# A change to a kernel

A Trainium2 kernel in raw Bass. Each change is traced through the code before it is run; then its result is given, and at the end why.

## The inputs

From the reference program:

~~~python
kernel_name = 'mk_seq_preln_d4_jaxref_r8_8ac91a'
~~~

The reference program's inputs, by name, type and shape:

~~~text
L0_attn_x: float32 [1, 2048, 128]
L0_attn_ln1_g: float32 [128]
L0_attn_ln1_b: float32 [128]
L0_attn_in_proj_w: float32 [128, 512]
L0_attn_conv_w: float32 [256, 1, 4]
L0_attn_conv_b: float32 [256]
L0_attn_x_proj_w: float32 [256, 40]
L0_attn_dt_proj_w: float32 [8, 256]
L0_attn_dt_proj_b: float32 [256]
L0_attn_A_log: float32 [256, 16]
L0_attn_D: float32 [256]
L0_attn_out_proj_w: float32 [256, 128]
L0_attn_ln2_g: float32 [128]
L0_attn_ln2_b: float32 [128]
L0_attn_ffn_w1: float32 [128, 512]
L0_attn_ffn_b1: float32 [512]
L0_attn_ffn_w2: float32 [512, 128]
L0_attn_ffn_b2: float32 [128]
L0_ffn_gate_w: float32 [128, 8]
L0_ffn_gate_b: float32 [8]
L0_ffn_w1: float32 [8, 128, 512]
L0_ffn_b1: float32 [8, 512]
L0_ffn_w2: float32 [8, 512, 128]
L0_ffn_b2: float32 [8, 128]
L1_attn_Wq: float32 [128, 128]
L1_attn_bq: float32 [128]
L1_attn_Wk: float32 [128, 128]
L1_attn_bk: float32 [128]
L1_attn_Wv: float32 [128, 128]
L1_attn_bv: float32 [128]
L1_attn_gamma: float32 [1]
L1_ffn_router_w: float32 [8, 128]
L1_ffn_w_gate: float32 [8, 128, 512]
L1_ffn_w_up: float32 [8, 128, 512]
L1_ffn_w_down: float32 [8, 512, 128]
L2_attn_Wq: float32 [128, 128]
L2_attn_bq: float32 [128]
L2_attn_Wk: float32 [128, 128]
L2_attn_bk: float32 [128]
L2_attn_Wv: float32 [128, 128]
L2_attn_bv: float32 [128]
L2_attn_Wo: float32 [128, 128]
L2_attn_bo: float32 [128]
L2_ffn_gate_w: float32 [128, 8]
L2_ffn_gate_b: float32 [8]
L2_ffn_w1: float32 [8, 128, 128]
L2_ffn_b1: float32 [8, 128]
L2_ffn_w2: float32 [8, 128, 128]
L2_ffn_b2: float32 [8, 128]
L2_ffn_w3: float32 [8, 128, 128]
L2_ffn_b3: float32 [8, 128]
L3_attn_w_qkv: float32 [128, 384]
L3_attn_w_o: float32 [128, 128]
L3_ffn_w1_w: float32 [512, 128]
L3_ffn_w1_s: float32 [512]
L3_ffn_w2_w: float32 [512, 128]
L3_ffn_w2_s: float32 [512]
L3_ffn_h1_w: float32 [512, 512]
L3_ffn_h1_s: float32 [512]
L3_ffn_h2_w: float32 [512, 512]
L3_ffn_h2_s: float32 [512]
L3_ffn_w3_w: float32 [128, 512]
L3_ffn_w3_s: float32 [128]
~~~

## The kernel

This version passes the check below. Parts that the changes do not touch are left out, as marked.

~~~python
from contextlib import ExitStack
import concourse.bass as bass
from concourse import mybir
F32 = mybir.dt.float32
BF16 = mybir.dt.bfloat16
U32 = mybir.dt.uint32
ALU = mybir.AluOpType
ACT = mybir.ActivationFunctionType
AX = mybir.AxisListType
ENGINE = mybir.EngineType
EVERY_ENGINE = [ENGINE.PE, ENGINE.Activation, ENGINE.Pool, ENGINE.DVE, ENGINE.SP]
P = 128
CT = 4
CW = CT * P
# ... lines 15 to 18 left out
class Core:
    def __init__(self, nc, ctx, t):
        self.nc, self.ctx, self.t = nc, ctx, t
        self.N = t["x"].shape[0]
        self.T = self.N // P
        self.C = self.T // CT
        self.E = t["moe0_gate_w"].shape[1]
        self.L = 0
        self.bank = [ctx.enter_context(nc.psum_tensor(f"bank{i}", [P, 512], F32)) for i in range(8)]
        self.X = self.sb("X", [P, self.T, P])
        self.xnT = self.sb("xnT", [P, self.N])
# ... lines 30 to 36 left out
        self.ident = self.sb("ident", [P, P])
# ... lines 38 to 49 left out
        self.ln_ev = self.sem("ln_ev")
        ROWS = (self.E * self.T + self.E) * P
        self.REGION, self.ROW = self.N, P + 2
        self.tri = self.sb("tri", [P, P], BF16)
        self.onesb = self.sb("onesb", [P, P], BF16)
        self.each = self.sb("each", [P, self.E])
        self.first_row = self.sb("first_row", [P, self.E])
        self.step = self.sb("step", [P, max(self.T, self.E + 2 * self.T)])
        self.token = self.sb("token", [P, 2, self.T], U32)
        self.blank = self.sb("blank", [P, 2 * self.E, self.ROW])
        self.slots = {n: nc.dram_tensor(f"{n}_slots", [ROWS, self.ROW], F32).ap() for n in ("moe0", "moe1")}
        self.answers = {n: nc.dram_tensor(f"{n}_answers", [2 * self.N + 2 * self.E * P, P], F32).ap()
                        for n in ("moe0", "moe1")}
# ... lines 63 to 66 left out
    def fill(self, sp):
        sp.wait_ge(self.made_blank, 1)
        E, REGION = self.E, self.REGION
# ... lines 70 to 75 left out
    def sb(self, name, shape, dt=F32, ctx=None):
        return (ctx or self.ctx).enter_context(self.nc.sbuf_tensor(name, shape, dt))
    def sem(self, name):
        handle = self.nc.alloc_semaphore(name=name)
        self.part_sems.append(handle)
        return handle
# ... lines 82 to 88 left out
    def norm_stats(self, h, X=None):
        v = self.nc.vector
        X = self.X if X is None else X
        tiles, done = self.sweeps[h], self.Q + h + 1
# ... lines 93 to 102 left out
    def norm_rows(self, L0, c, X=None, keep=None):
        v = self.nc.vector
        X = self.X if X is None else X
        if c < 2:
            v.wait_ge(self.ln_rs, self.Q + c + 1)
        if L0 + c >= 2 and keep is None:
            v.wait_ge(self.ln_tr, L0 + c - 1)
        for i in range(CT):
            n = c * CT + i
            dst = self.xn[:, (L0 + c) % 2, i, :] if keep is None else keep[:, n, 0:P]
            last = v.tensor_scalar(dst, X[:, n, :], self.meanvar[:, n, 0:1],
                                   self.rstd[:, n:n + 1], ALU.subtract, ALU.mult)
        last.then_inc(self.ln_xn, 1)
    def norm_vector(self, L0, X=None, keep=None):
        for h in range(len(self.sweeps)):
            self.norm_stats(h, X)
        for c in range(self.C):
            self.norm_rows(L0, c, X, keep)
    def norm_pow(self, h):
        tiles = self.sweeps[h]
# ... lines 123 to 129 left out
    def norm_tensor(self, L, bank=None, kept=None):
        pe = self.nc.tensor
        pe.wait_ge(self.ln_xn, L + 1)
        behind = 0 if bank is not None else 1
        if L > behind:
            pe.wait_ge(self.ln_ev, L - behind)
        dst = self.norm_bank(L) if bank is None else bank
        for i in range(CT):
            last = pe.transpose(dst[:, i * P:(i + 1) * P], self.xn[:, L % 2, i, :] if kept is None else kept[:, i, 0:P],
                                self.ident[:])
        last.then_inc(self.ln_tr, 1)
    def norm_bank(self, L):
        return self.bank[6 + L % 2]
    def norm_scalar(self, L, dst):
        self.nc.scalar.wait_ge(self.ln_tr, L + 1)
        self.nc.scalar.activation(dst, self.norm_bank(L)[:], ACT.Copy).then_inc(self.ln_ev, 1)
# ... lines 146 to 148 left out
def mamba(k):
    nc, t, N, C, T = k.nc, k.t, k.N, k.C, k.T
# ... lines 151 to 153 left out
    R = t["dt_proj_w"].shape[0]
    FB = t["ffn_w1"].shape[1] // P
    KC = t["conv_wT"].shape[0]
    PAD = KC - 1
    BC = 2 * NS
    assert H == 2 and BC == 32 and R <= 32
    bank = k.bank
    tmp = ExitStack()
    sb = lambda name, shape, dt=F32: k.sb(name, shape, dt, tmp)
    cols = lambda c: slice(c * CW, (c + 1) * CW)
    tiles_of = lambda c: slice(c * CT, (c + 1) * CT)
    def wait(engine, sem, count):
        if count > 0:
            engine.wait_ge(sem, count)
    with tmp:
# ... lines 169 to 217 left out
        with nc.Block() as block:
# ... lines 219 to 243 left out
            def _(pool):
# ... lines 245 to 250 left out
                g.affine_select(out=k.ident[:], in_=k.ident[:], compare_op=ALU.not_equal, fill=1.0, base=0,
                                pattern=[[-1, P]], channel_multiplier=1).then_inc(c_id, 1)
# ... lines 253 to 266 left out
                def select(part):
                    g.affine_select(out=sel[:], in_=sel[:], compare_op=ALU.not_equal, fill=1.0, base=-32 * part,
                                    pattern=[[-1, BC], [0, P]], channel_multiplier=1).then_inc(m_sel, 1)
                    pool.wait_ge(m_sel, part)
                def add_bias(c):
                    pool.wait_ge(s_xo, c + 1)
                    xt = k.X[:, tiles_of(c), :]
                    g.tensor_tensor(xt, xt, w2b[:, None, :].to_broadcast([P, CT, P]), ALU.add).then_inc(s_xb, 1)
# ... lines 275 to 279 left out
                g.memset(k.onesb[:], 1.0)
                g.memset(k.tri[:], 1.0).then_inc(c_more, 1)
                add_bias(0)
# ... lines 283 to 289 stand in the diff
                g.iota(k.blank[:, :, P].bitcast(U32), pattern=[[P, 2 * k.E]], base=2 * k.N, channel_multiplier=1)\
                    .then_inc(k.made_blank, 1)
# ... lines 292 to 393 left out
            def _(pe):
# ... lines 395 to 400 left out
                def turn(c):
                    if c == 0:
                        pe.wait_ge(c_id, 1)
                    pe.wait_ge(s_xn, c + 1)
                    wait(pe, s_tev, c)
                    for i in range(CT):
                        last = nc.tensor.transpose(bank[7][:, i * P:(i + 1) * P], k.xn[:, c % 2, i, :], k.ident[:])
                    last.then_inc(s_tr, 1)
# ... lines 409 to 418 left out
                def gate(c):
                    wait(pe, s_zev, H * c)
                    for hh in range(H):
                        nc.tensor.matmul(bank[2 + hh][:], inw[:, DI + hh * P:DI + (hh + 1) * P],
                                         xpad[:, PAD + c * CW:PAD + (c + 1) * CW], start=True, stop=True).then_inc(s_z, 1)
# ... lines 424 to 461 left out
                def take_turned(c):
                    act.wait_ge(s_tr, c + 1)
                    nc.scalar.activation(xpad[:, PAD + c * CW:PAD + (c + 1) * CW], bank[7][:], ACT.Identity, bias=b1[:],
                                         scale=g1[:]).then_inc(s_tev, 1)
# ... lines 466 to 538 left out
        hT = [dtx[:].rearrange("p h n -> p (h n)")[:, b * FB * CW:(b + 1) * FB * CW].rearrange("p (f w) -> p f w", f=FB)
              for b in range(2)]
# ... lines 541 to 543 left out
        with nc.Block() as block:
# ... lines 545 to 575 left out
                def turn(c):
                    pe.wait_ge(f_xn, c + 1)
                    if c == 0:
                        pe.wait_ge(q_dBx, U)
                    wait(pe, f_tev, c)
                    for i in range(CT):
                        last = nc.tensor.transpose(b_bank[:, i * P:(i + 1) * P], k.xn[:, c % 2, i, :], k.ident[:])
                    last.then_inc(f_tr, 1)
# ... lines 584 to 639 left out
                def take_turned(c):
                    act.wait_ge(f_tr, c + 1)
                    nc.scalar.activation(k.xnT[:, cols(c)], b_bank[:], ACT.Identity, bias=b2[:], scale=g2[:])\
                        .then_inc(f_tev, 1)
# ... lines 644 to 658 left out
            def _(dve):
# ... lines 660 to 665 left out
                def gated(c):
                    dve.wait_ge(q_yc, H * (c + 1))
                    v.tensor_tensor(yT[:], yT[:], sz[:, :, cols(c)], ALU.mult).then_inc(q_yg, 1)
                def residual(c):
                    dve.wait_ge(o_mm, c + 1)
                    xt = x1[:, tiles_of(c), :]
# ... lines 672 to 714 left out
                def add_x1(c):
                    xt = k.X[:, tiles_of(c), :]
                    v.tensor_tensor(xt, xt, x1[:, tiles_of(c), :], ALU.add).then_inc(f_x, 1)
                def add_ffn(c):
                    dve.wait_ge(f_x, c + 1)
                    dve.wait_ge(f_y, c + 1)
                    xt = k.X[:, tiles_of(c), :]
# ... lines 722 to 761 left out
def top_two(k, dve, act_sem, src, top, ti, tf, s):
    nc = k.nc
    for i in range(k.T):
        last = nc.vector.max(top[:, i, :], src[:, i, :])
    last.then_inc(s, 1)
    dve.wait_ge(s, act_sem + 1)
    for i in range(k.T):
        last = nc.vector.max_index(ti[:, i, :], top[:, i, :], src[:, i, :])
    last.then_inc(s, 1)
    dve.wait_ge(s, act_sem + 2)
    nc.vector.tensor_copy(tf[:], ti[:, :, 0:2]).then_inc(s, 1)
def experts(k, name, gated):
    nc, t, C, T, E = k.nc, k.t, k.C, k.T, k.E
    L0, bank, pre = k.L, k.bank, name
    F = t[pre + "_w1"].shape[2]
# ... lines 777 to 810 stand in the diff
        mine = sb("mine", [P, NT])
        whoi, basei = sb("whoi", [P, NT], U32), sb("basei", [P, NT], U32)
# ... lines 813 to 837 stand in the diff
                for dst, src in gates:
                    sp.dma_start(dst, src).then_inc(g_w, 16)
                for dst, src in weights:
                    sp.dma_start(dst, src).then_inc(s_w, 16)
            @block.gpsimd
# ... lines 843 to 890 stand in the diff
                        last.then_inc(s_ct, 1)
                        pe.wait_ge(s_cc, 3 + c)
                        if c >= 2:
                            pe.wait_ge(s_bx, c - 1)
                        for i in range(CT):
                            last = nc.tensor.matmul(bank[6 + c % 2][:, i * P:(i + 1) * P], combT[:, c * CT + i, :], bd[:],
# ... lines 897 to 899 left out
            def _(dve):
                v = nc.vector
                n = 0
                def step(ins):
                    nonlocal n
# ... lines 905 to 946 stand in the diff
                step(v.tensor_copy(ends[:, 0:1], tiles[:, 0:1]))
                for e in range(1, E):
                    step(v.tensor_tensor(ends[:, e:e + 1], ends[:, e - 1:e], tiles[:, e:e + 1], ALU.add))
                at = k.step[:, 0:NT]
                step(v.tensor_tensor(past[:], every(ends, NT), at[:, :, None].to_broadcast([P, NT, E]), ALU.is_le))
                step(v.tensor_tensor(used[:], past[:], every(tiles, NT), ALU.mult))
# ... lines 953 to 959 left out
                v.tensor_copy(whoi[:], mine[:])
                v.tensor_copy(basei[:], base[:]).then_inc(s_table, 1)
                if not gated:
                    m = 0
                    def also(ins):
                        nonlocal m
# ... lines 966 to 994 stand in the diff
            if i >= 0:
                engine.wait_ge(s_out[i % NY], 16 * (i // NY + 1))
        def values(engine, table, i, top_value):
            reason = "counted up to the number of tiles, and the expert is held below their number"
            return nc.values_load_multi_w_load_instructions(
                table[0:1, i:min(i + GROUP, NT)], engines=[engine], min_val=0, max_val=top_value,
                skip_runtime_bounds_check_because=reason)[1]
        with nc.Block() as block:
            @block.sync
            def _(sp):
                sp.wait_ge(s_sent, 16 * 2 * T)
                for i in range(NT):
                    if i % GROUP == 0:
                        rows_of = values(ENGINE.SP, basei, i, slots.shape[0] - P)
                    sent_out(sp, i - NB)
                    sp.dma_start(xg[:, i % NB, :], slots[bass.ds(rows_of[i % GROUP], P), :]).then_inc(s_ld[i % NB], 16)
                for i in range(NT - NY, NT):
# ... lines 1012 to 1020 stand in the diff
            def _(pool):
                for i in range(NT):
                    pool.wait_ge(s_yw, i + 1)
                    index = xg[:, i % NB, P:P + 1].bitcast(U32)
                    nc.gpsimd.indirect_dma_start(answers, bass.IndirectOffsetOnAxis(index, 0), yw[:, i % NY, :], None)\
                        .then_inc(s_out[i % NY], 16)
            @block.tensor
            def _(pe):
                experts_of = {}
                def turn_x(i):
                    loaded(pe, i)
                    wait(pe, s_xT, i)
# ... lines 1033 to 1119 stand in the diff
                        weigh(i - 1)
                def both(c):
# ... lines 1122 to 1128 stand in the diff
                for c in range(C):
                    if c + 1 < C:
                        both(c + 1)
                    onto_x(c)
def linear(k):
    nc, t, C, T = k.nc, k.t, k.C, k.T
    L0, bank = k.L, k.bank
    EPSA = 1e-6
    tmp = ExitStack()
    sb = lambda n, shape, dt=F32: k.sb("lin_" + n, shape, dt, tmp)
    sem = lambda n: k.sem("lin_" + n)
    with tmp:
        wqk, bqk, wv = sb("wqk", [P, 2 * P]), sb("bqk", [1, 2 * P]), sb("wv", [P, P])
        bv, gam = sb("bv", [P, 1]), sb("gam", [P, 1])
        rows = sb("rows", [P, T, P + 4])
# ... lines 1144 to 1151 left out
        lw, s_g, s_p, s_v, s_m, s_h = (sem(n) for n in ("w", "g", "pow", "v", "m", "half"))
        s_o, s_x, s_row = sem("o"), sem("x"), sem("row")
        s_S, s_S1, s_T, s_TQ, s_r, s_rs = (sem(n) for n in ("gram", "gram_taken", "T", "T_taken", "r", "r_steps"))
        with nc.Block() as block:
            @block.sync
            def _(sp):
                with nc.allow_non_contiguous_dma(reason="small weights"):
                    for dst, src in ((wqk[:, 0:P], t["lin_wqT"]), (wqk[:, P:2 * P], t["lin_wkT"]), (wv[:], t["lin_wv"]),
# ... lines 1160 to 1163 left out
                        sp.dma_start(dst, src).then_inc(lw, 16)
# ... lines 1165 to 1178 left out
            def _(pe):
# ... lines 1180 to 1190 left out
                for a in range(2):
                    at = slice((1 - a) * P, (2 - a) * P)
# ... lines 1193 to 1275 left out
def deep(k):
    nc, t, C, T, E = k.nc, k.t, k.C, k.T, k.E
    L0, bank = k.L, k.bank
    RING, PROBS, COMB, START = 12, 8, 11, 12
    PARTS3 = 3 * E
    IND = 32
    tmp = ExitStack()
    sb = lambda n, shape, dt=F32: k.sb("deep_" + n, shape, dt, tmp)
    sem = lambda n: k.sem("deep_" + n)
    units = E * C
    with tmp:
        gw, gb = sb("gw", [P, E]), sb("gb", [E, 1])
        w1, w2, w3 = (sb(n, [P, E, P]) for n in ("w1", "w2", "w3"))
        c1, c2, c3 = (sb(n, [P, E]) for n in ("c1", "c2", "c3"))
        lg = sb("lg", [E, k.N])
        mxs, mx, sm = sb("mxs", [E, C]), sb("mx", [E, 1]), sb("sm", [E, 1])
        pr, top, ti = sb("pr", [P, T, E]), sb("top", [P, T, E]), sb("ti", [P, T, E], U32)
        tf = sb("tf", [P, T, 2])
        pick = [sb(f"pick{j}", [P, T, E]) for j in range(2)]
# ... lines 1295 to 1299 left out
        h1, h2 = sb("h1", [P, 2, CW]), sb("h2", [P, 2, CW])
# ... lines 1301 to 1307 left out
            sem(n) for n in ("lg", "lge", "mx", "ex", "scaled", "pt", "top", "cb", "ct", "cte"))
        s_a, s_ae, s_b, s_be, s_y, s_ye, s_sp, s_pd, s_v, s_vs, s_vt, s_vte, s_o, s_x = (
            sem(n) for n in ("a", "ae", "b", "be", "y", "ye", "spread", "prod", "v", "vsteps", "vt", "vte", "o", "x"))
        mat = lambda n: t[n].rearrange("e p o -> p e o")
        col = lambda n: t[n].rearrange("e p -> p e")
        def wait(engine, sem, count):
            if count > 0:
                engine.wait_ge(sem, count)
# ... lines 1316 to 1344 left out
                def turn(c):
                    k.norm_tensor(L0 + c, bank[7])
                def gate(c):
                    if c == 0:
                        pe.wait_ge(g_w, 32)
                    wait(pe, s_lge, c)
                    nc.tensor.matmul(bank[6][0:E, :], gw[:], xT(c), start=True, stop=True).then_inc(s_lg, 1)
# ... lines 1352 to 1424 left out
                def take_turned(c):
                    act.wait_ge(k.ln_tr, L0 + c + 1)
                    nc.scalar.activation(k.xnT[:, c * CW:(c + 1) * CW], bank[7][:], ACT.Copy).then_inc(k.ln_ev, 1)
# ... lines 1428 to 1431 left out
                def exponentials():
                    act.wait_ge(s_mx, 2)
                    nc.scalar.activation(lg[:], lg[:], ACT.Exp, bias=mx[:], accum_out=sm[:]).then_inc(s_ex, 1)
# ... lines 1435 to 1490 left out
                def step(ins):
                    nonlocal n
                    n += 1
                    ins.then_inc(s_cb, 1)
                    dve.wait_ge(s_cb, n)
# ... lines 1496 to 1548 left out
def softmax_mixer(k, name, windowed):
    nc, t, C, T = k.nc, k.t, k.C, k.T
    bank = k.bank
    HEADS, HD = 16, P // 16
# ... lines 1553 to 1561 left out
    sb = lambda n, shape, dt=F32: k.sb(f"{name}_{n}", shape, dt, tmp)
    sem = lambda n: k.sem(f"{name}_{n}")
# ... lines 1564 to 1572 left out
        place = None if windowed else sb("place", [P, 2])
# ... lines 1574 to 1617 left out
        L0 = k.L
        def wait(engine, sem, count):
            if count > 0:
                engine.wait_ge(sem, count)
# ... lines 1622 to 1637 left out
            def turn(pe, y, src, n, done):
                pe.wait_ge(s_sp, 4 * y + 4)
                if y < 2:
                    pe.wait_ge(s_const, y + 1)
                    if not windowed:
                        pe.wait_ge(s_place, y + 1)
                for g in range(G):
                    last = nc.tensor.transpose(bf16_bank(n)[:, g * P:(g + 1) * P],
                                               src[y % 2][:, 2 * g:2 * g + 2].rearrange("p h s d -> p (h s d)"),
                                               k.identb[:])
                last.then_inc(done, 1)
# ... lines 1649 to 1797 left out
            def take_turned(act, c):
                act.wait_ge(k.ln_tr, L0 + c + 1)
                nc.scalar.activation(k.xnT[:, c * CW:(c + 1) * CW], bank[7][:], ACT.Copy).then_inc(k.ln_ev, 1)
# ... lines 1801 to 1976 left out
                def step(ins):
                    nonlocal n
                    n += 1
                    ins.then_inc(s_bi, 1)
                    pool.wait_ge(s_bi, n)
# ... lines 1982 to 2063 left out
def split_in_parts(k, pool, y, qk, qp, kp, left, s_sp, first=True):
    g = k.nc.gpsimd
    HEADS, HD = qk.shape[2], qk.shape[3]
    count = 5 if first else 4
    wide = lambda a, n: a[:, :, None, :].to_broadcast([P, HEADS, n, HD])
# ... lines 2069 to 2084 left out
def all_keys(k, name, b, tmp):
    nc, T, bank = k.nc, k.T, k.bank
    HEADS, HD = 16, P // 16
    G, ROWS = HEADS // 2, 6 * HD + 4
    unit = lambda n: [2 * (4 * (n // 2) + m) + n % 2 for m in range(4)]
    sb = lambda n, shape, dt=F32: k.sb(f"{name}_all_{n}", shape, dt, tmp)
    sem = lambda n: k.sem(f"{name}_all_{n}")
# ... lines 2092 to 2099 left out
    flat = lambda a: a.rearrange("p g q -> p (g q)")
# ... lines 2101 to 2104 left out
        sem(n) for n in ("bias", "xs", "qkv", "raw", "split", "kt", "qt", "ev", "ks", "s", "tile_max", "mx", "mp", "mt",
                         "q2", "kv", "t", "ex", "pv", "osb", "to_q", "rec", "on", "to_d", "onT", "proj", "x"))
# ... lines 2107 to 2140 left out
            def step(ins):
                nonlocal n
                n += 1
                ins.then_inc(s_bi, 1)
                pool.wait_ge(s_bi, n)
# ... lines 2146 to 2267 left out
def ffn3(k):
    nc, t, C = k.nc, k.t, k.C
    L0, bank = k.L, k.bank
    F = t["f3_w1"].shape[1]
    FB = F // P
    tmp = ExitStack()
    sb = lambda n, shape, dt=F32: k.sb("f3_" + n, shape, dt, tmp)
    sem = lambda n: k.sem("f3_" + n)
    with tmp:
# ... lines 2277 to 2281 left out
        sg = sb("sg", [P, 2, CW])
# ... lines 2283 to 2285 left out
        lw, s_ab, s_sg, s_a, s_m, s_g, s_y, s_ys, s_x = (
            sem(n) for n in ("w", "ab", "sg", "a", "m", "g", "y", "ys", "x"))
# ... lines 2288 to 2314 left out
        with nc.Block() as block:
# ... lines 2316 to 2368 left out
            def _(dve):
# ... lines 2370 to 2372 left out
                with dve.Fori(0, C // 2) as it:
# ... lines 2374 to 2381 left out
                    for b in range(2):
                        q = it * 2 + b
                        dve.wait_ge(s_y, q + 1)
                        v.tensor_tensor(ys[:], bank[b][:].rearrange("p (i d) -> p i d", i=CT),
                                        s3[:, None, :].to_broadcast([P, CT, P]), ALU.mult).then_inc(s_ys, 1)
                        dve.wait_ge(s_ys, q + 3)
                        xt = k.X[:, bass.ds(q * CT, CT), :]
                        v.tensor_tensor(xt, xt, ys[:], ALU.add).then_inc(s_x, 1)
                        dve.wait_ge(s_x, q + 1)
def store(k, out):
    with k.nc.Block() as block:
        @block.sync
        def _(sp):
            sp.dma_start(out.rearrange("(t p) d -> p t d", p=P), k.X[:]).then_inc(k.stored, 16)
            sp.wait_ge(k.stored, 16)
# ... lines 2397 to 2414 left out
NAMES = {
# ... lines 2416 to 2418 left out
    "conv_wT": ("L0_attn_conv_w", lambda a: a.reshape(a.shape[0], a.shape[2]).T),
    "conv_b": ("L0_attn_conv_b", None), "x_proj_w": ("L0_attn_x_proj_w", None),
    "dt_proj_w": ("L0_attn_dt_proj_w", None), "dt_proj_b": ("L0_attn_dt_proj_b", None),
    "A_log": ("L0_attn_A_log", None), "D": ("L0_attn_D", None), "out_proj_w": ("L0_attn_out_proj_w", None),
    "ln2_g": ("L0_attn_ln2_g", None), "ln2_b": ("L0_attn_ln2_b", None),
# ... lines 2424 to 2430 stand in the diff
    "lin_gamma": ("L1_attn_gamma", None),
    "moe1_gate_w": ("L1_ffn_router_w", lambda a: a.T), "moe1_w1": ("L1_ffn_w_gate", None),
# ... lines 2433 to 2447 left out
def rotary_table(np, n, half, base=10000.0):
# ... lines 2449 to 2451 left out
def kernel(**inputs):
# ... lines 2453 to 2462 left out
    shape = inputs["L0_attn_x"].shape
# ... lines 2464 to 2469 left out
~~~

## The check

Each version is built for the chip and then run in the instruction-level simulator with its race detector on. The run must end, and the outputs must be finite and agree with the reference within bounds. A version can fail by a data race, a semaphore race, a deadlock, NaN or inf, wrong values, a read of memory that it has not written, or a refusal by the build. The simulator fills memory that was never written with NaN and refuses most reads of bytes that still belong to an earlier tile. The race detector takes semaphore waits and drains, with what follows from them, as order. Queue order serves between TensorE's matmuls and transposes, except in the row-tile case below; on another engine it does not order a compute instruction's write after an earlier compute instruction's read, whatever the distance. It also counts as data races, when nothing orders them, two engines on one PSUM bank and 32-partition quadrant, reads included; two matmuls from different row tiles of one tiling mode into one bank and quadrant; and two Pool instructions in which different Q7 cores both read or both write the same 16 partitions, the cores being counted from each operand's start partition. A wait on an engine's compute instruction covers its earlier compute instructions. Most reads of SBUF or PSUM bytes last written under another tensor's name are refused, padding included.

## Change 1, to the kernel above

~~~diff
--- before.py
+++ after.py
@@ -283,7 +283,7 @@
                 g.iota(k.each[:], pattern=[[1, k.E]], base=0, channel_multiplier=0, **exact)
                 g.iota(k.first_row[:], pattern=[[k.REGION, k.E]], base=0, channel_multiplier=0, **exact)
                 g.iota(k.step[:], pattern=[[1, k.step.shape[1]]], base=0, channel_multiplier=0, **exact)
-                g.iota(k.token[:], pattern=[[k.N, 2], [P, T]], base=0, channel_multiplier=1)
+                g.iota(k.token[:], pattern=[[k.N, 2], [1, T]], base=0, channel_multiplier=T)
                 pool.wait_ge(c_more, 1)
                 g.affine_select(out=k.tri[:], in_=k.tri[:], compare_op=ALU.is_gt, fill=0.0, base=0, pattern=[[1, P]],
                                 channel_multiplier=-1)
@@ -777,34 +777,36 @@
     FB = F // P
     ROW = k.ROW
     NT = 2 * T + E - 1
-    NB, NY, GROUP = 12, 6, 13
+    NB, NY, NH, GROUP = 12, 6, 3, 13
     slots, answers = k.slots[name], k.answers[name]
     tmp = ExitStack()
     sb = lambda n, shape, dt=F32: k.sb(f"{name}_{n}", shape, dt, tmp)
     sem = lambda n: k.sem(f"{name}_{n}")
+    def wait(engine, sem, count):
+        if count > 0:
+            engine.wait_ge(sem, count)
     with tmp:
         gw = sb("gw", [P, E])
         gb = None if gated else sb("gb", [P, E])
         wa = sb("wa", [P, E, F])
         wu = sb("wu", [P, E, F]) if gated else None
         wd = sb("wd", [P, E, FB, P])
-        ba = None if gated else sb("ba", [P, E, F])
+        ba = None if gated else sb("ba", [P, E, FB])
         bd = None if gated else sb("bd", [E, P])
         comb = None if gated else sb("comb", [P, T, E])
         combT = None if gated else sb("combT", [E, T, P])
-        lg = sb("lg", [P, T, E])
-        top = sb("top", [P, T, E])
-        ti = sb("ti", [P, T, E], U32)
-        tf = sb("tf", [P, T, 2])
+        place = None if gated else [sb(f"place{j}", [P, T, E]) for j in range(2)]
+        lg, top = sb("lg", [P, T, E]), sb("top", [P, T, E])
+        ti, tf = sb("ti", [P, T, E], U32), sb("tf", [P, T, 2])
         ex, den = sb("ex", [P, T]), sb("den", [P, T])
         pick = [sb(f"pick{j}", [P, T, E]) for j in range(2)]
-        picked = sb("picked", [P, T, E])
         pickedb = sb("pickedb", [P, T, E], BF16)
-        total, totalb = sb("total", [P, E]), sb("totalb", [P, E], BF16)
+        here, before = sb("here", [P, C, E]), sb("before", [P, C + 1, E], BF16)
         rank = sb("rank", [P, T, E])
-        place = [sb(f"place{j}", [P, T, E]) for j in range(2)]
+        at_j = [sb(f"at{j}", [P, CT, E]) for j in range(2)]
         slotf = sb("slotf", [P, 2, T])
-        slot = sb("slot", [P, 2 * T], U32)
+        slot = sb("slot", [P, 2, T], U32)
+        total = sb("total", [P, E])
         over, tiles, ends = sb("over", [P, E, T]), sb("tiles", [P, E]), sb("ends", [P, E])
         past, used = sb("past", [P, NT, E]), sb("used", [P, NT, E])
         who, gone, left, base = (sb(n, [P, NT]) for n in ("who", "gone", "left", "base"))
@@ -813,25 +815,27 @@
         rows = [sb(f"rows{j}", [P, T, ROW]) for j in range(2)]
         xg = sb("xg", [P, NB, ROW])
         xgT = sb("xgT", [P, 2, P])
-        sg = sb("sg", [P, 2, F]) if gated else None
-        h = sb("h", [P, 2, F])
-        hT = sb("hT", [P, 2, FB, P])
+        wac = sb("wac", [P, 2, F])
+        wuc = sb("wuc", [P, 2, F]) if gated else None
+        h1 = sb("h1", [P, 2, F])
+        hT = sb("hT", [P, NH, FB, P])
         yw = sb("yw", [P, NY, P])
         back = sb("back", [P, C, 2, CT, P])
         g_w, g_mm, g_top, g_ex = sem("gate_w"), sem("gate_mm"), sem("gate_top"), sem("gate_ex")
-        s_w, s_v, s_rank, s_rows, s_same, s_slot, s_table, s_sent = (
-            sem(n) for n in ("weights", "routing", "rank", "rows", "same_rows", "slot", "table", "sent"))
+        s_w, s_v, s_pick, s_rank, s_id, s_share, s_same, s_slot, s_table, s_sent = (
+            sem(n) for n in ("weights", "routing", "picked", "rank", "ids", "shares", "same_rows", "slot", "table", "sent"))
+        s_den = sem("difference")
         s_ct, s_cc, s_bo, s_bx = (sem(n) for n in ("comb_turned", "comb_copied", "bias_out", "bias_added"))
         weights = [(wa[:], t[pre + "_w1"].rearrange("e p f -> p e f"))]
         if gated:
             weights.append((wu[:], t[pre + "_wu"].rearrange("e p f -> p e f")))
         else:
-            weights.append((ba[:].rearrange("p e f -> p (e f)"),
-                            t[pre + "_b1"].rearrange("e f -> (e f)").partition_broadcast(P)))
+            weights.append((ba[:], t[pre + "_b1T"]))
         weights.append((wd[:], t[pre + "_w2"].rearrange("e (f p) d -> p e f d", p=P)))
         gates = [(gw[:], t[pre + "_gate_w"])]
         if not gated:
             gates += [(gb[:], t[pre + "_gate_b"].partition_broadcast(P)), (bd[:], t[pre + "_b2"])]
+        of = lambda c: slice(c * CT, (c + 1) * CT)
         with nc.Block() as block:
             @block.sync
             def _(sp):
@@ -843,48 +847,72 @@
             def _(pool):
                 k.norm_pool()
                 pool.wait_ge(k.filled, 16 * k.FILLS)
-                pool.wait_ge(s_rows, 3)
-                pool.wait_ge(s_same, C)
-                pool.wait_ge(s_slot, 1)
-                for i in range(T):
-                    for j in range(2):
-                        index = slot[:, j * T + i:j * T + i + 1]
-                        nc.gpsimd.indirect_dma_start(slots, bass.IndirectOffsetOnAxis(index, 0), rows[j][:, i, :], None)\
-                            .then_inc(s_sent, 16)
+                pool.wait_ge(s_id, 2)
+                for c in range(C):
+                    pool.wait_ge(s_same, c + 1)
+                    pool.wait_ge(s_share, 2 * (c + 1))
+                    pool.wait_ge(s_slot, c + 1)
+                    for i in range(c * CT, (c + 1) * CT):
+                        for j in range(2):
+                            index = slot[:, j, i:i + 1]
+                            nc.gpsimd.indirect_dma_start(slots, bass.IndirectOffsetOnAxis(index, 0), rows[j][:, i, :], None)\
+                                .then_inc(s_sent, 16)
             @block.scalar
             def _(act):
+                def take_turned(c):
+                    k.norm_scalar(L0 + c, k.xnT[:, c * CW:(c + 1) * CW])
+                    nc.scalar.activation(rows[1][:, of(c), 0:P], rows[0][:, of(c), 0:P], ACT.Copy).then_inc(s_same, 1)
+                def exponentials(c):
+                    act.wait_ge(s_den, c + 1)
+                    nc.scalar.activation(ex[:, of(c)], den[:, of(c)], ACT.Exp).then_inc(g_ex, 1)
+                take_turned(0)
                 for c in range(C):
-                    k.norm_scalar(L0 + c, k.xnT[:, c * CW:(c + 1) * CW])
-                    tiles = slice(c * CT, (c + 1) * CT)
-                    nc.scalar.activation(rows[1][:, tiles, 0:P], rows[0][:, tiles, 0:P], ACT.Copy).then_inc(s_same, 1)
-                act.wait_ge(s_v, 2)
-                nc.scalar.activation(ex[:], den[:], ACT.Exp).then_inc(g_ex, 1)
+                    if c + 1 < C:
+                        take_turned(c + 1)
+                    exponentials(c)
             @block.tensor
             def _(pe):
-                turn = lambda c: k.norm_tensor(L0 + c, kept=rows[0][:, c * CT:(c + 1) * CT, :])
+                def turn(c):
+                    k.norm_tensor(L0 + c, kept=rows[0][:, of(c), :])
+                def gate(c):
+                    pe.wait_ge(k.ln_ev, L0 + c + 1)
+                    for i in range(c * CT, (c + 1) * CT):
+                        last = nc.tensor.matmul(bank[1 + c % 2][:, (i % CT) * E:(i % CT + 1) * E], k.xnT[:, i * P:(i + 1) * P],
+                                                gw[:], start=True, stop=True)
+                    last.then_inc(g_mm, 1)
+                def ranks(c):
+                    pe.wait_ge(s_pick, c + 1)
+                    dst = bank[3 + c % 2][:, 0:CT * E]
+                    flat = pickedb[:, of(c), :].rearrange("p t e -> p (t e)")
+                    nc.tensor.matmul(dst, k.tri[:], flat, start=True, stop=False)
+                    nc.tensor.matmul(dst.rearrange("p (t e) -> p t e", e=E), k.onesb[:],
+                                     before[:, c, None, :].to_broadcast([P, CT, E]), start=False, stop=False)
+                    for i in range(1, CT):
+                        last = nc.tensor.matmul(dst[:, i * E:CT * E], k.onesb[:], flat[:, 0:(CT - i) * E], start=False,
+                                                stop=(i == CT - 1))
+                    last.then_inc(s_rank, 1)
                 pe.wait_ge(g_w, 16 * len(gates))
                 turn(0)
+                gate(0)
+                turn(1)
                 for c in range(C):
                     if c + 1 < C:
-                        turn(c + 1)
-                    pe.wait_ge(k.ln_ev, L0 + c + 1)
-                    for i in range(c * CT, (c + 1) * CT):
-                        last = nc.tensor.matmul(bank[5][:, i * E:(i + 1) * E], k.xnT[:, i * P:(i + 1) * P], gw[:],
-                                                start=True, stop=True)
-                last.then_inc(g_mm, 1)
-                pe.wait_ge(s_v, 8)
-                flat = pickedb[:].rearrange("p t e -> p (t e)")
-                nc.tensor.matmul(bank[4][:, 0:T * E], k.tri[:], flat, start=True, stop=False)
-                for i in range(1, T):
-                    last = nc.tensor.matmul(bank[4][:, i * E:T * E], k.onesb[:], flat[:, 0:(T - i) * E], start=False,
-                                            stop=(i == T - 1))
-                last.then_inc(s_rank, 1)
-                pe.wait_ge(s_v, 10)
-                nc.tensor.matmul(bank[3][:, 0:E], k.onesb[:], totalb[:], start=True, stop=True).then_inc(s_rank, 1)
+                        if c + 1 >= 2:
+                            pe.wait_ge(s_den, c)
+                        gate(c + 1)
+                    if c >= 2:
+                        pe.wait_ge(s_slot, c - 1)
+                    ranks(c)
+                    if c + 2 < C:
+                        turn(c + 2)
+                pe.wait_ge(s_pick, C + 1)
+                nc.tensor.matmul(bank[5][:, 0:E], k.onesb[:], before[:, C, :], start=True, stop=True).then_inc(s_rank, 1)
                 if not gated:
                     pe.wait_ge(s_cc, 2)
                     for c in range(C):
                         pe.wait_ge(s_cc, 2 + c)
+                        if c < 2:
+                            pe.wait_ge(s_den, C)
                         for i in range(CT):
                             last = nc.tensor.transpose(bank[1 + c % 2][0:E, i * P:(i + 1) * P], comb[:, c * CT + i, :],
                                                        k.ident[:])
@@ -905,42 +933,68 @@
                     n += 1
                     ins.then_inc(s_v, 1)
                     dve.wait_ge(s_v, n)
-                wide = lambda a: a[:, :, None].to_broadcast([P, T, E])
+                wide = lambda a, m: a[:, :, None].to_broadcast([P, m, E])
                 every = lambda a, m: a[:, None, :].to_broadcast([P, m, E])
+                share = [rows[j][:, :, P + 1] for j in range(2)]
+                def choose(c):
+                    dve.wait_ge(g_mm, c + 1)
+                    logits = bank[1 + c % 2][:, 0:CT * E].rearrange("p (t e) -> p t e", t=CT)
+                    if gated:
+                        step(v.tensor_copy(lg[:, of(c)], logits))
+                    else:
+                        step(v.tensor_tensor(lg[:, of(c)], logits, every(gb, CT), ALU.add))
+                    for i in range(c * CT, (c + 1) * CT):
+                        last = v.max(top[:, i, :], lg[:, i, :])
+                    step(last)
+                    for i in range(c * CT, (c + 1) * CT):
+                        last = v.max_index(ti[:, i, :], top[:, i, :], lg[:, i, :])
+                    v.tensor_tensor(den[:, of(c)], top[:, of(c), 1], top[:, of(c), 0], ALU.subtract).then_inc(s_den, 1)
+                    step(last)
+                    step(v.tensor_copy(tf[:, of(c)], ti[:, of(c), 0:2]))
+                    for j in range(2):
+                        last = v.tensor_tensor(pick[j][:, of(c)], wide(tf[:, of(c), j], CT), every(k.each, CT), ALU.is_equal)
+                    step(last)
+                    step(v.tensor_tensor(pickedb[:, of(c)], pick[0][:, of(c)], pick[1][:, of(c)], ALU.add))
+                    v.nop().then_inc(s_pick, 1)
+                    step(v.tensor_reduce(here[:, c], pickedb[:, of(c)].rearrange("p t e -> p e t"), AX.X, ALU.add))
+                    step(v.tensor_tensor(before[:, c + 1], before[:, c], here[:, c], ALU.add))
+                def slots_of(c):
+                    dve.wait_ge(g_ex, c + 1)
+                    step(v.tensor_scalar(den[:, of(c)], ex[:, of(c)], 1.0, None, ALU.add))
+                    v.reciprocal(share[0][:, of(c)], den[:, of(c)]).then_inc(s_share, 1)
+                    dve.wait_ge(s_rank, c + 1)
+                    ranks = bank[3 + c % 2][:, 0:CT * E].rearrange("p (t e) -> p t e", t=CT)
+                    step(v.tensor_tensor(rank[:, of(c)], ranks, every(k.first_row, CT), ALU.add))
+                    for j in range(2):
+                        last = v.tensor_tensor(at_j[j][:], rank[:, of(c)], pick[j][:, of(c)], ALU.mult)
+                    step(last)
+                    for j in range(2):
+                        last = v.tensor_reduce(slotf[:, j, of(c)], at_j[j][:], AX.X, ALU.add)
+                    step(last)
+                    v.tensor_copy(slot[:, :, of(c)], slotf[:, :, of(c)]).then_inc(s_slot, 1)
+                    dve.wait_ge(s_share, 2 * c + 1)
+                    v.tensor_tensor(share[1][:, of(c)], ex[:, of(c)], share[0][:, of(c)], ALU.mult).then_inc(s_share, 1)
                 for j in range(2):
-                    v.tensor_copy(rows[j][:, :, P].bitcast(U32), k.token[:, j, :]).then_inc(s_rows, 1)
-                k.norm_vector(L0, keep=rows[0])
-                dve.wait_ge(g_mm, 1)
-                logits = bank[5][:, 0:T * E].rearrange("p (t e) -> p t e", t=T)
-                if gated:
-                    step(v.tensor_copy(lg[:], logits))
-                else:
+                    v.tensor_copy(rows[j][:, :, P].bitcast(U32), k.token[:, j, :]).then_inc(s_id, 1)
+                step(v.memset(before[:, 0], 0.0))
+                k.norm_stats(0)
+                k.norm_rows(L0, 0, keep=rows[0])
+                k.norm_stats(1)
+                if not gated:
                     dve.wait_ge(g_w, 16 * len(gates))
-                    step(v.tensor_tensor(lg[:], logits, every(gb, T), ALU.add))
-                top_two(k, dve, 0, lg, top, ti, tf, g_top)
-                step(v.tensor_tensor(den[:], top[:, :, 1], top[:, :, 0], ALU.subtract))
-                dve.wait_ge(g_top, 3)
-                for j in range(2):
-                    step(v.tensor_tensor(pick[j][:], wide(tf[:, :, j]), every(k.each, T), ALU.is_equal))
-                dve.wait_ge(g_ex, 1)
-                step(v.tensor_scalar(den[:], ex[:], 1.0, None, ALU.add))
-                share = [rows[j][:, :, P + 1] for j in range(2)]
-                step(v.reciprocal(share[0], den[:]))
-                v.tensor_tensor(share[1], ex[:], share[0], ALU.mult).then_inc(s_rows, 1)
-                step(v.tensor_tensor(picked[:], pick[0][:], pick[1][:], ALU.add))
-                step(v.tensor_copy(pickedb[:], picked[:]))
-                step(v.tensor_reduce(total[:], picked[:].rearrange("p t e -> p e t"), AX.X, ALU.add))
-                step(v.tensor_copy(totalb[:], total[:]))
-                dve.wait_ge(s_rank, 1)
-                step(v.tensor_tensor(rank[:], bank[4][:, 0:T * E].rearrange("p (t e) -> p t e", t=T),
-                                     every(k.first_row, T), ALU.add))
-                for j in range(2):
-                    step(v.tensor_tensor(place[j][:], rank[:], pick[j][:], ALU.mult))
-                    step(v.tensor_reduce(slotf[:, j, :], place[j][:], AX.X, ALU.add))
-                v.tensor_copy(slot[:], slotf[:].rearrange("p j t -> p (j t)")).then_inc(s_slot, 1)
-                dve.wait_ge(s_rank, 2)
+                k.norm_rows(L0, 1, keep=rows[0])
+                choose(0)
+                slots_of(0)
+                for c in range(1, C):
+                    if c + 1 < C:
+                        k.norm_rows(L0, c + 1, keep=rows[0])
+                    choose(c)
+                    if c == C - 1:
+                        v.nop().then_inc(s_pick, 1)
+                    slots_of(c)
+                dve.wait_ge(s_rank, C + 1)
                 per_tile = lambda a: a[:, :, None].to_broadcast([P, E, T])
-                step(v.tensor_copy(total[:], bank[3][:, 0:E]))
+                step(v.tensor_copy(total[:], bank[5][:, 0:E]))
                 step(v.tensor_scalar(base[:, 0:T], k.step[:, 0:T], float(P), None, ALU.mult))
                 step(v.tensor_tensor(over[:], per_tile(total), base[:, None, 0:T].to_broadcast([P, E, T]), ALU.is_gt))
                 step(v.tensor_reduce(tiles[:], over[:], AX.X, ALU.add))
@@ -966,29 +1020,26 @@
                         m += 1
                         ins.then_inc(s_cc, 1)
                         dve.wait_ge(s_cc, m)
-                    dve.wait_ge(s_rows, 3)
+                    dve.wait_ge(s_share, 2 * C)
                     for j in range(2):
-                        step(v.tensor_tensor(place[j][:], pick[j][:], wide(share[j]), ALU.mult))
+                        step(v.tensor_tensor(place[j][:], pick[j][:], wide(share[j], T), ALU.mult))
                     also(v.tensor_tensor(comb[:], place[0][:], place[1][:], ALU.add))
                     also(v.nop())
                     for c in range(C):
                         dve.wait_ge(s_ct, c + 1)
-                        also(v.tensor_copy(combT[:, c * CT:(c + 1) * CT, :],
+                        also(v.tensor_copy(combT[:, of(c), :],
                                            bank[1 + c % 2][0:E, :].rearrange("p (i q) -> p i q", i=CT)))
                         dve.wait_ge(s_bo, c + 1)
-                        xt = k.X[:, c * CT:(c + 1) * CT, :]
+                        xt = k.X[:, of(c), :]
                         v.tensor_tensor(xt, bank[6 + c % 2][:].rearrange("p (i d) -> p i d", i=CT), xt, ALU.add)\
                             .then_inc(s_bx, 1)
         k.end_norm()
         s_ld = [sem(f"load{b}") for b in range(NB)]
         s_out = [sem(f"out{b}") for b in range(NY)]
-        s_tx, s_xT, s_g, s_u, s_sg, s_hh, s_th, s_hT, s_y, s_yw = (
-            sem(n) for n in ("tx", "xT", "g", "u", "sg", "hh", "th", "hT", "y", "yw"))
+        s_tx, s_xT, s_wc, s_g, s_u, s_h1, s_hT, s_y, s_yw = (
+            sem(n) for n in ("tx", "xT", "w_copied", "g", "u", "h1", "hT", "y", "yw"))
         s_back, s_sum, s_x = [sem(f"back{c}") for c in range(C)], sem("sum"), sem("x")
         hidden_done = s_u if gated else s_g
-        def wait(engine, sem, count):
-            if count > 0:
-                engine.wait_ge(sem, count)
         def loaded(engine, i):
             engine.wait_ge(s_ld[i % NB], 16 * (i // NB + 1))
         def sent_out(engine, i):
@@ -1012,9 +1063,8 @@
                     sent_out(sp, i)
                 for c in range(C):
                     for j in range(2):
-                        a = j * k.N + c * CW
-                        sp.dma_start(back[:, c, j], answers[a:a + CW, :].rearrange("(t p) d -> p t d", p=P))\
-                            .then_inc(s_back[c], 16)
+                        mine_of = answers[j * k.N:(j + 1) * k.N, :].rearrange("(p t) d -> p t d", t=T)
+                        sp.dma_start(back[:, c, j], mine_of[:, of(c), :]).then_inc(s_back[c], 16)
                 for c in range(C):
                     sp.wait_ge(s_back[c], 16 * 2)
             @block.gpsimd
@@ -1033,87 +1083,96 @@
                     nc.tensor.transpose(bank[0][:, 0:P], xg[:, i % NB, 0:P], k.ident[:]).then_inc(s_tx, 1)
                 def hidden(i):
                     pe.wait_ge(s_xT, i + 1)
-                    wait(pe, s_sg if gated else s_hh, i - 1)
-                    one = bass.ds(experts_of[i], 1)
-                    flat = lambda w: w[:, one, :].rearrange("p o f -> p (o f)")
-                    nc.tensor.matmul(bank[1 + i % 2][:], xgT[:, i % 2, :], flat(wa), start=True, stop=True).then_inc(s_g, 1)
+                    pe.wait_ge(s_wc, i + 1)
+                    wait(pe, s_h1, i - 1)
+                    for f in range(FB):
+                        last = nc.tensor.matmul(bank[1 + i % 2][:, f * P:(f + 1) * P], wac[:, i % 2, f * P:(f + 1) * P],
+                                                xgT[:, i % 2, :], start=True, stop=True)
+                    last.then_inc(s_g, 1)
                     if gated:
-                        wait(pe, s_hh, i - 1)
-                        nc.tensor.matmul(bank[3 + i % 2][:], xgT[:, i % 2, :], flat(wu), start=True, stop=True)\
-                            .then_inc(s_u, 1)
-                def turn_h(i):
-                    pe.wait_ge(s_hh, i + 1)
-                    wait(pe, s_hT, i - 1)
-                    for f in range(FB):
-                        last = nc.tensor.transpose(bank[5 + 2 * (i % 2)][:, f * P:(f + 1) * P],
-                                                   h[:, i % 2, f * P:(f + 1) * P], k.ident[:])
-                    last.then_inc(s_th, 1)
+                        wait(pe, s_hT, i - 1)
+                        for f in range(FB):
+                            last = nc.tensor.matmul(bank[3 + i % 2][:, f * P:(f + 1) * P], wuc[:, i % 2, f * P:(f + 1) * P],
+                                                    xgT[:, i % 2, :], start=True, stop=True)
+                        last.then_inc(s_u, 1)
                 def down(i):
                     pe.wait_ge(s_hT, i + 1)
-                    wait(pe, s_yw, i)
+                    wait(pe, s_yw, i - 1)
                     one = bass.ds(experts_of[i], 1)
                     for f in range(FB):
-                        last = nc.tensor.matmul(bank[6][:, 0:P], hT[:, i % 2, f, :],
+                        last = nc.tensor.matmul(bank[6 + i % 2][:, 0:P], hT[:, i % NH, f, :],
                                                 wd[:, one, f, :].rearrange("p o d -> p (o d)"),
                                                 start=(f == 0), stop=(f == FB - 1))
                     last.then_inc(s_y, 1)
                 pe.wait_ge(s_w, 16 * len(weights))
                 for i in range(-2, NT + 1):
                     if 0 <= i + 2 < NT:
-                        if (i + 2) % GROUP == 0:
-                            experts_of.update(enumerate(values(ENGINE.PE, whoi, i + 2, E - 1), i + 2))
                         turn_x(i + 2)
                     if 0 <= i + 1 < NT:
                         hidden(i + 1)
-                    if 0 <= i < NT:
-                        turn_h(i)
                     if 0 <= i - 1:
+                        if (i - 1) % GROUP == 0:
+                            experts_of.update(enumerate(values(ENGINE.PE, whoi, i - 1, E - 1), i - 1))
                         down(i - 1)
             @block.scalar
             def _(act):
-                def gate(i):
+                def take_xT(i):
+                    act.wait_ge(s_tx, i + 1)
+                    wait(act, hidden_done, i - 1)
+                    nc.scalar.activation(xgT[:, i % 2, :], bank[0][:, 0:P], ACT.Copy).then_inc(s_xT, 1)
+                def silu(i):
                     act.wait_ge(s_g, i + 1)
-                    wait(act, s_hh, i - 1)
-                    nc.scalar.activation(sg[:, i % 2, :], bank[1 + i % 2][:], ACT.Silu).then_inc(s_sg, 1)
-                def take_hT(i):
-                    act.wait_ge(s_th, i + 1)
-                    wait(act, s_y, i - 1)
-                    nc.scalar.activation(hT[:, i % 2].rearrange("p f q -> p (f q)"), bank[5 + 2 * (i % 2)][:],
-                                         ACT.Copy if gated else ACT.Relu).then_inc(s_hT, 1)
-                for i in range(-1, NT):
-                    if gated and i + 1 < NT:
-                        gate(i + 1)
-                    if i >= 0:
-                        take_hT(i)
+                    wait(act, s_hT, i - 1)
+                    nc.scalar.activation(h1[:, i % 2, :], bank[1 + i % 2][:], ACT.Silu).then_inc(s_h1, 1)
+                def relu(i):
+                    act.wait_ge(s_h1, i + 1)
+                    wait(act, s_y, i - NH + 1)
+                    nc.scalar.activation(hT[:, i % NH].rearrange("p f q -> p (f q)"), h1[:, i % 2, :], ACT.Relu)\
+                        .then_inc(s_hT, 1)
+                for i in range(-2, NT):
+                    if 0 <= i + 2 < NT:
+                        take_xT(i + 2)
+                    if 0 <= i + 1 < NT:
+                        if gated:
+                            silu(i + 1)
+                        else:
+                            relu(i + 1)
             @block.vector
             def _(dve):
                 v = nc.vector
                 experts_of = {}
-                def take_xT(i):
-                    dve.wait_ge(s_tx, i + 1)
+                def copy_weights(i):
+                    one = bass.ds(experts_of[i], 1)
+                    flat = lambda w: w[:, one, :].rearrange("p o f -> p (o f)")
                     wait(dve, hidden_done, i - 1)
-                    v.tensor_copy(xgT[:, i % 2, :], bank[0][:, 0:P]).then_inc(s_xT, 1)
+                    if gated:
+                        v.tensor_copy(wuc[:, i % 2, :], flat(wu))
+                    v.tensor_copy(wac[:, i % 2, :], flat(wa)).then_inc(s_wc, 1)
                 def inner(i):
                     dve.wait_ge(hidden_done, i + 1)
-                    wait(dve, s_th, i - 1)
+                    tiles_of = lambda a: a.rearrange("p (f q) -> p f q", f=FB)
                     if gated:
-                        dve.wait_ge(s_sg, i + 1)
-                        v.tensor_tensor(h[:, i % 2, :], bank[3 + i % 2][:], sg[:, i % 2, :], ALU.mult).then_inc(s_hh, 1)
+                        dve.wait_ge(s_h1, i + 1)
+                        wait(dve, s_y, i - NH + 1)
+                        v.tensor_tensor(hT[:, i % NH], tiles_of(bank[3 + i % 2][:]), tiles_of(h1[:, i % 2, :]), ALU.mult)\
+                            .then_inc(s_hT, 1)
                     else:
                         bias = ba[:, bass.ds(experts_of[i], 1), :].rearrange("p o f -> p (o f)")
-                        v.tensor_tensor(h[:, i % 2, :], bank[1 + i % 2][:], bias, ALU.add).then_inc(s_hh, 1)
+                        wait(dve, s_hT, i - 1)
+                        v.tensor_tensor(tiles_of(h1[:, i % 2, :]), tiles_of(bank[1 + i % 2][:]),
+                                        bias[:, :, None].to_broadcast([P, FB, P]), ALU.add).then_inc(s_h1, 1)
                 def weigh(i):
                     loaded(dve, i)
                     dve.wait_ge(s_y, i + 1)
                     sent_out(dve, i - NY)
-                    v.tensor_scalar(yw[:, i % NY, :], bank[6][:, 0:P], xg[:, i % NB, P + 1:P + 2], None, ALU.mult)\
+                    v.tensor_scalar(yw[:, i % NY, :], bank[6 + i % 2][:, 0:P], xg[:, i % NB, P + 1:P + 2], None, ALU.mult)\
                         .then_inc(s_yw, 1)
                 dve.wait_ge(s_w, 16 * len(weights))
                 for i in range(-2, NT + 1):
                     if 0 <= i + 2 < NT:
-                        if not gated and (i + 2) % GROUP == 0:
+                        if (i + 2) % GROUP == 0:
                             experts_of.update(enumerate(values(ENGINE.DVE, whoi, i + 2, E - 1), i + 2))
-                        take_xT(i + 2)
+                        copy_weights(i + 2)
                     if 0 <= i + 1 < NT:
                         inner(i + 1)
                     if 0 <= i - 1:
@@ -1122,7 +1181,7 @@
                     dve.wait_ge(s_back[c], 16 * 2)
                     v.tensor_tensor(back[:, c, 0], back[:, c, 0], back[:, c, 1], ALU.add).then_inc(s_sum, 1)
                 def onto_x(c):
-                    xt = k.X[:, c * CT:(c + 1) * CT, :]
+                    xt = k.X[:, of(c), :]
                     dve.wait_ge(s_sum, c + 1)
                     v.tensor_tensor(xt, xt, back[:, c, 0], ALU.add).then_inc(s_x, 1)
                 both(0)
@@ -2424,7 +2483,7 @@
     "ffn_w1": ("L0_attn_ffn_w1", None), "ffn_b1": ("L0_attn_ffn_b1", None),
     "ffn_w2": ("L0_attn_ffn_w2", None), "ffn_b2": ("L0_attn_ffn_b2", None),
     "moe0_gate_w": ("L0_ffn_gate_w", None), "moe0_gate_b": ("L0_ffn_gate_b", None),
-    "moe0_w1": ("L0_ffn_w1", None), "moe0_b1": ("L0_ffn_b1", None),
+    "moe0_w1": ("L0_ffn_w1", None), "moe0_b1T": ("L0_ffn_b1", lambda a: a.reshape(a.shape[0], a.shape[1] // P, P).transpose(2, 0, 1)),
     "moe0_w2": ("L0_ffn_w2", None), "moe0_b2": ("L0_ffn_b2", None),
     "lin_wqT": ("L1_attn_Wq", lambda a: a.T), "lin_wkT": ("L1_attn_Wk", lambda a: a.T), "lin_wv": ("L1_attn_Wv", None),
     "lin_bq": ("L1_attn_bq", None), "lin_bk": ("L1_attn_bk", None), "lin_bv": ("L1_attn_bv", None),
~~~

### Trace

1. The hunks in order.
   - The `k.token` iota goes from `t*P + p` to `p*T + t`.
   - Tiles: `ba` becomes `[P,E,FB]`. `before`, `here`, `at_j`, `wac`, `wuc`, `h1` and a three-slot `hT` are new. `picked`, `totalb`, `sg` and `h` go.
   - Semaphores: `s_pick`, `s_id`, `s_share` and `s_den` arrive, and `s_rows` goes.
   - Routing is cut into chunks over banks 1/2 (logits), 3/4 (ranks) and 5 (total).
   - The comb code waits on `s_share` and `s_den`.
   - The answers are read back as `(p t)`.
   - The hidden product comes out already transposed, weights are copied by VectorE, `xgT` is copied by ScalarE, and `down` uses banks 6/7.
   - `moe0_b1T` enters NAMES.

2. Token numbering. Row (p,t) carries `j*N + p*T + t`. The return is `answers[j*N:(j+1)*N].rearrange("(p t) d -> p t d", t=T)`, and `mine_of[:, of(c), :]` is `[P,CT,P]`, so partition p, tile t reads row `p*T+t`. That matches `k.X[:, of(c), :]`. Blank rows start at `2*k.N`, above every token. The numbers agree.

3. Do the chunked ranks equal the old ones? For tile t of chunk c, `tri` gives earlier partitions, and the loop i=1..3 adds tile t-i for i up to t. `onesb` against `before[:, c]`, broadcast over CT, adds all earlier chunks. `before[:,0]` is a stepped memset. `before[:,c+1]=before[:,c]+here[:,c]` holds per-partition counts of at most T, which stay exact in bf16 for T up to 256. `start=True` stands only on the first matmul of the bank, over all CT*E columns, so the later ones accumulate as the Trainium skill's PSUM page describes. `tensor_reduce` writes fp32 `here`. Values hold.

4. Is the nop increment of `s_pick` safe? The PSUM page warns that a nop signals dispatch only. Here `step(v.tensor_tensor(pickedb...))` has already waited on `s_v` for completion, and `before[:, c]` was stepped in `choose(c-1)`. The extra nop follows the stepped write of `before[:, C]`. PE waits 1..C, then C+1, and only DVE increments.

5. `choose` and `slots_of`. `v.max` is stepped before `max_index` and `den` read `top`. `step(last)` is attached to `max_index` after `den` is issued, which still waits on `max_index`. ScalarE reads `den` after `s_den >= c+1`, and DVE overwrites it after `g_ex >= c+1`. `share[0]` gives `s_share = 2c+1`, waited on before `share[1]` is formed. `at_j` is reused per chunk, but the reduces that read it are stepped.

6. PSUM reuse in phase one. `gate(2)` writes bank 1 after `s_den >= 1`; that instruction follows the stepped `lg` read of bank 1. `gate(3)` waits for 2. `ranks(2)` waits `s_slot >= 1`, after the stepped read of bank 3. `total` lands in bank 5 alone. The comb transposes into banks 1/2 wait `s_den >= C`. Norm banks 6/7 have all been evacuated before the bias matmuls, because `gate` waits on every `k.ln_ev`. No bank pair meets.

7. Can phase one lock, with C=4 as an example?
   - PE runs turn0, gate0, turn1, gate1, ranks0, turn2, gate2, ranks1, turn3, gate3, ranks2, ranks3.
   - DVE runs rows0, rows1, choose0, slots0, rows2, choose1, slots1, rows3, choose2, slots2, choose3, slots3.
   - ScalarE's `exponentials(0)` follows `take_turned(1)`, which needs turn1 and rows1, both earlier. `slots_of(1)` needs `take_turned(2)`, hence turn2 after ranks0, which needs only `s_pick` 1. For `slots_of(2)`, ranks2 needs gate3, hence turn3 and rows3, which DVE issued first.
   - At the end `s_rank` C+1 needs `s_pick` C+1, issued before `slots_of(C-1)`.

   No cycle.

8. Norm split: `norm_stats(0)`, rows 0, `norm_stats(1)`, rows 1. `norm_rows` waits `ln_rs` only for c<2, at `Q+c+1`, which fits two sweeps. The body of `sweeps` is left out; nothing printed contradicts it.

9. The scatter. Pool needs `s_id` 2 and, per chunk, `s_same`, `s_share` 2(c+1), `s_slot` c+1. These cover columns P, 0:P, P+1 and the index. DVE's later writes go to other chunks' bytes.

10. Phase-two arithmetic. `wac` slice f as stationary and `xgT` as moving give `[f, q]`, exactly the stationary layout `down` wants with `wd[:, one, f, :]`. The bias `ba[p,e,f] = b1[e, f*P+p]` equals `reshape(E,FB,P).transpose(2,0,1)`, broadcast over q. The DMA shapes agree at `[P,E,FB]`.

11. Phase-two hazards.
    - `xgT` and `wac` slot i%2: both writers wait `hidden_done >= i-1`, so hidden(i-2) is complete. In the gated case `s_u` follows `s_g` on PE. `wuc` is written just before `wac`, whose increment covers it.
    - Bank 1+i%2: `s_h1 >= i-1`. Bank 3+i%2: `s_hT >= i-1`.
    - `h1` slot: its writers wait `s_hT >= i-1` in both forms.
    - `hT` slot i%3: `s_y >= i-2`, so down(i-3) is done.
    - Bank 6+i%2: `s_yw >= i-1`, so weigh(i-2) is done.
    - Bank 0: `turn_x(i)` waits `s_xT >= i`.

    Each count is met exactly.

12. Phase-two progress, middle trip i=2. PE does turn_x(4) after `s_xT` 4, hidden(3) after `s_wc` 4, `s_h1` 2, `s_hT` 2, and then down(1). DVE does copy(4) after hidden_done 3, inner(3) after `s_y` 1, and weigh(1) after `s_y` 2. ScalarE does take_xT(4), then silu(3) or relu(3). At i=1 down(0) needs `s_hT` 1, from inner(0) or relu(0). First trips have wait counts of zero or less, which `wait` skips. The last trip, i=NT, only does down and weigh NT-1. It drains.

13. Registers: PE loads `whoi` from i-1=0 just before `down(0)`. DVE loads at i+2=0 and keeps the older value for `inner(i+1)`, as its bias path did. In the gated form DVE gains these loads; PE already made them in both calls. The register allocator is not printed.

14. Space and names. Gated growth with F=512 is 18 KiB for `wac`, `wuc`, `h1`, `hT` against 12 KiB removed, while ungated loses the large `ba`. `picked`, `place` and `totalb` have no printed stale reader, and `total` is still declared. Every new compute operand is SBUF, or PSUM written by TensorE or read by DVE or ScalarE, which is legal.

15. Weighing. No fault follows from the printed lines. The riskiest new access is the PE read of `before[:, c]` and `pickedb` behind a nop's increment, closed by the `dve.wait_ge(s_v, n)` inside `step` ahead of that nop. Residual doubt lies in the left-out norm sweeps and in register use. The forecast is a pass.

Verdict before the run: it passes the check (chance of passing: 84 in 100).

### Result

The version passed the check. It also gave the right result on a Trainium2 chip.

## Why change 1 passed

A near version deadlocked:

~~~text
DeadlockException: Deadlock detected!
simulate(): machine quiescent with 52 timeline(s) still parked — deadlock:
  core 0 I-2721: parked on SemWait { wait: SyncWait { sync_type: semaphore, id: 120, ant_name: Some("moe0_shares"), wait_mode: sem_ge_imm, wait_value: Some(2), wait_reg: None }, receive_overhead_ns: 8 }
  core 0 I-2833: parked on SemWait { wait: SyncWait { sync_type: semaphore, id: 107, ant_name: Some("ln_tr"), wait_mode: sem_ge_imm, wait_value: Some(2), wait_reg: None }, receive_overhead_ns: 8 }
[cut]
~~~

From that version to this one:

~~~diff
--- before.py
+++ after.py
@@ -894,9 +894,7 @@
                 pe.wait_ge(g_w, 16 * len(gates))
                 turn(0)
+                gate(0)
                 turn(1)
-                gate(0)
                 for c in range(C):
-                    if c + 2 < C:
-                        turn(c + 2)
                     if c + 1 < C:
                         if c + 1 >= 2:
@@ -906,4 +904,7 @@
                         pe.wait_ge(s_slot, c - 1)
                     ranks(c)
+                    if c + 2 < C:
+                        turn(c + 2)
+                pe.wait_ge(s_pick, C + 1)
                 nc.tensor.matmul(bank[5][:, 0:E], k.onesb[:], before[:, C, :], start=True, stop=True).then_inc(s_rank, 1)
                 if not gated:
@@ -976,5 +977,5 @@
                 for j in range(2):
                     v.tensor_copy(rows[j][:, :, P].bitcast(U32), k.token[:, j, :]).then_inc(s_id, 1)
-                v.memset(before[:, 0], 0.0)
+                step(v.memset(before[:, 0], 0.0))
                 k.norm_stats(0)
                 k.norm_rows(L0, 0, keep=rows[0])
@@ -982,6 +983,6 @@
                 if not gated:
                     dve.wait_ge(g_w, 16 * len(gates))
+                k.norm_rows(L0, 1, keep=rows[0])
                 choose(0)
-                k.norm_rows(L0, 1, keep=rows[0])
                 slots_of(0)
                 for c in range(1, C):
@@ -989,4 +990,6 @@
                         k.norm_rows(L0, c + 1, keep=rows[0])
                     choose(c)
+                    if c == C - 1:
+                        v.nop().then_inc(s_pick, 1)
                     slots_of(c)
                 dve.wait_ge(s_rank, C + 1)
~~~

The easiest break is the issue order across TensorE, VectorE and ScalarE. TensorE's `turn(1)` waits on `k.ln_xn` for `k.norm_rows(L0, 1, keep=rows[0])`, and VectorE's `choose(0)` opens with `dve.wait_ge(g_mm, c + 1)`, which `gate(0)` meets. The passing version issues `gate(0)` before `turn(1)`, and those rows before `choose(0)`.

The near version reversed both. `turn(1)` stood ahead of `gate(0)` and waited for rows behind `choose(0)`; `choose(0)` waited for `gate(0)`. By the code this is a certain cycle. The message fits: `ln_tr` at value 2 is ScalarE's `take_turned(1)`, so `turn(1)` never completed, and `moe0_shares` at 2 is Pool waiting on `slots_of(0)`. Only these two of the 52 parked timelines are visible, so the TensorE and VectorE ends are read from the code.

A second cycle lay behind it: `turn(2)` before `ranks(0)` needs rows issued after `slots_of(0)`, which waits for `s_rank`. It was not run, since with `turn(1)` done `ln_tr` would have reached 2. The passing code puts `turn(c + 2)` after `ranks(c)`.

The deciding rule, that a wait placed ahead of its own cause on an in-order queue never ends, comes from the code, with the message agreeing.

The trace in hindsight. The forecast was right. Step 7 decided it: it lists the TensorE and VectorE queues for C=4, brings in ScalarE's order where the others depend on it, and notes that `take_turned(1)` needs "turn1 and rows1, both earlier", and that turn2 comes "after ranks0". The queue lists and the second of these notes hold the orders the near version broke. Step 15 ranked the nop behind `s_pick` as the riskiest access, though the near version's run failed on the order of step 7. Step 8 rested on the left-out `sweeps`, and step 13 on an unprinted register allocator; the passing build and run settle both for this version. The chip run gave the right result as well.

To carry over. When a phase is cut into chunks interleaved over several engines, write out each queue's issue order for the first chunks and check that every wait's producer stands ahead of anything that depends on that wait, the prefetched `turn` and `norm_rows` calls included.
